# A change to a kernel

A Trainium2 kernel in raw Bass. Each change is traced through the code before it is run; then its result is given, and at the end why.

## The inputs

From the reference program:

~~~python
kernel_name = 'mk_metaformer_d1_conv_nhwc512_r4_04e763'
~~~

The reference program's inputs, by name, type and shape:

~~~text
x: float32 [4, 32, 49, 128]
L0_conv_Wq: float32 [128, 128]
L0_conv_Wk: float32 [128, 128]
L0_conv_Wv: float32 [128, 128]
L0_conv_Wp: float32 [128, 128]
L0_conv_bp: float32 [128]
L0_conv_wq: float32 []
L0_conv_wk: float32 []
L0_conv_wv: float32 []
L0_conv_wa: float32 []
L0_conv_wp: float32 []
L0_ffn_Wg: float32 [128, 8]
L0_ffn_W1: float32 [8, 128, 512]
L0_ffn_b1: float32 [8, 512]
L0_ffn_W2: float32 [8, 512, 128]
L0_ffn_b2: float32 [8, 128]
~~~

## The kernel

This version passes the check below. Parts that the changes do not touch are left out, as marked.

~~~python
from contextlib import ExitStack
import concourse.bass as bass
from concourse import mybir
ALU = mybir.AluOpType
ACT = mybir.ActivationFunctionType
# ... lines 6 to 11 stand in the diff
        self.engine, self.semaphore, self.base, self.count = engine, semaphore, 0, 0
    def mark(self, instruction):
        instruction.then_inc(self.semaphore, 1)
        self.count += 1
        return self.count
    def wait(self, mark):
        self.engine.wait_ge(self.semaphore, self.base + mark)
def metaformer_block(nc, x, Wq, Wk, Wv, Wp, bp, lif_w, Wg, W1, b1, W2, b2, out):
    T, B, N, C = x.shape
    TB = T * B
    E, _, HID = W1.shape
    HB = HID // 128
    HEADS = 8
    D = C // HEADS
    NPAD = 64
    PAIRS = TB // 2
    LN1_EPS, LN2_EPS, GATE_EPS = 1e-6, 1e-5, 1e-6
    TOK = TB * N
    TILES = TOK // 128
    R = 7
    G = TILES // R
    SB = 8
    BLOCKS = TB // SB
    BC = SB * N
    LAG = 7
    SLOTS = BLOCKS + LAG
    assert C == 128 and TB == 128 and HID % 128 == 0 and TOK % (128 * R) == 0 and N <= NPAD and BC <= 512
# ... lines 39 to 44 stand in the diff
        return W * g // BC
    def norm2_block(g):
# ... lines 47 to 53 stand in the diff
            if (norm1_slot[g] + 1 if norm1_slot[g] > -1 else -1) == slot:
                got += [("turn", 0, g, c) for c in range(2)]
        if slot + 1 < BLOCKS:
# ... lines 57 to 65 stand in the diff
                + [(1, g) for g in range(G) if norm2_slot[g] == slot])
    norm_order = [x for s in range(-1, END) for x in norms(s)]
    norm_rank = {x: i for i, x in enumerate(norm_order)}
    item_rank, ring = {}, {}
    for s in range(-1, END):
        ring[s] = ring_items(s)
        for it in ring[s]:
            item_rank[it] = len(item_rank)
    ctx = ExitStack()
    with ctx:
        def sb(name, shape, dt=F32):
            return ctx.enter_context(nc.sbuf_tensor(name, shape, dt))
        def sem(name):
            return ctx.enter_context(nc.semaphore(name))
        PS = ctx.enter_context(nc.psum_tensor("PS", [128, 8, 512], F32))
        RING, KVT_BANK, KV_BANK, Y_BANK, PERM_BANK = 0, 2, 3, 5, 7
        X = sb("X", [128, TILES, C])
        XD = sb("XD", [128, R, C])
        XN = sb("XN", [128, R, C])
        xT = sb("xT", [128, TOK])
        spikes = [sb(f"spikes{i}", [128, 3, SB, NPAD], BF16) for i in range(2)]
        H = [sb(f"H{i}", [128, SB, 4, N]) for i in range(3)]
# ... lines 88 to 91 left out
        KV = [sb(f"KV{i}", [128, 4, 2, 128], BF16) for i in range(2)]
        Y = sb("Y", [128, C, PAIRS], F16)
        HY = sb("HY", [128, N, B])
        VY = sb("VY", [128, N, B])
        ysp = [sb(f"ysp{i}", [128, B, N], BF16) for i in range(2)]
        osp = sb("osp", [128, TOK], BF16)
        shift = sb("shift", [128, 2, 304], F16)
        mask = sb("mask", [128, HEADS, D])
        identf = sb("identf", [128, 128])
        identb = sb("identb", [128, 128], BF16)
        ones = HY[:].rearrange("p n b -> p (n b)")[:, 0:608].rearrange("p (a b) -> p a b", a=2)
# ... lines 103 to 112 left out
        ln = sb("ln", [128, 2, 6, TILES])
        Wg_s = sb("Wg_s", [128, E])
        W1_s = sb("W1_s", [128, E, HID])
        W2_s = sb("W2_s", [128, E, HB, C])
# ... lines 117 to 131 stand in the diff
        ffn_in = sem("ffn_in")
        consts = sem("consts")
        dve = sem("dve_step")
# ... lines 135 to 144 left out
        xn_ready = sem("xn_ready")
        xt_turned = sem("xt_turned")
        ring_done = sem("ring_done")
        ring_copied = sem("ring_copied")
# ... lines 149 to 154 left out
        y_copied = sem("y_copied")
# ... lines 156 to 160 left out
        osp_turned = sem("osp_turned")
        res_added = sem("res_added")
# ... lines 163 to 173 stand in the diff
        PERM = [(n, min(n + 14, N)) for n in range(0, N, 14)]
        @block.sync
        def _(sp):
            for g in range(G):
                sp.dma_start(X[:, R * g:R * g + R, :], x_v[:, R * g:R * g + R, :]).then_inc(x_in[g], 16)
            sp.dma_start(W1_s[:], W1.rearrange("e c h -> c e h")).then_inc(ffn_in, 16)
            sp.dma_start(W2_s[:], W2.rearrange("e (b h) c -> h e b c", h=128)).then_inc(ffn_in, 16)
            sp.dma_start(b1r[:], b1.rearrange("e (b h) -> (e b) h", h=128)).then_inc(ffn_in, 16)
            sp.dma_start(b2b[:], b2.rearrange("e c -> (e c)").partition_broadcast(128)
                         .rearrange("p (e c) -> p e c", c=C)).then_inc(ffn_in, 16)
# ... lines 184 to 189 stand in the diff
            sp.wait_ge(stored, 16 * G)
        @block.gpsimd
        def _(pool):
            steps = Steps(pool, pools)
# ... lines 194 to 196 left out
            pool.memset(Y[:], 0.0).then_inc(consts, 1)
            steps.wait(3)
            one = ones[:, 0, 0:128]
            pool.affine_select(out=identf[:], in_=one, compare_op=ALU.is_equal, fill=0.0, base=0,
                               pattern=[[-1, 128]], channel_multiplier=1).then_inc(consts, 1)
            pool.affine_select(out=identb[:], in_=one, compare_op=ALU.is_equal, fill=0.0, base=0,
                               pattern=[[-1, 128]], channel_multiplier=1).then_inc(consts, 1)
            pool.affine_select(out=shift[:], in_=ones, compare_op=ALU.is_equal, fill=0.0, base=127,
                               pattern=[[-64, 2], [-1, 304]], channel_multiplier=1).then_inc(pools, 1)
            steps.count += 1
            steps.wait(steps.count)
            pool.memset(shift[64:128, 0, :], 0.0).then_inc(consts, 1)
            pool.memset(shift[0:64, 1, :], 0.0).then_inc(consts, 1)
            pool.wait_ge(consts, 5)
            m1 = pool.affine_select(out=mask[:], in_=ones[:, 0, 0:128].rearrange("p (h d) -> p h d", d=D),
                                    compare_op=ALU.is_ge, fill=0.0, base=0,
                                    pattern=[[-D, HEADS], [0, D]], channel_multiplier=1)
            m = steps.mark(m1)
            steps.wait(m)
            pool.affine_select(out=mask[:], in_=mask[:], compare_op=ALU.is_ge, fill=0.0, base=D - 1,
# ... lines 217 to 223 stand in the diff
                if k:
# ... lines 225 to 234 stand in the diff
                for i, w in enumerate((Wq, Wk, Wv, Wp)):
                    act.dma_start(wrow[:, i, :], w).then_inc(w_in, 16)
                act.dma_start(lw[:], lif_w.partition_broadcast(128)).then_inc(w_in, 16)
                act.dma_start(bp_c[:], bp.rearrange("(c a) -> c a", a=1)).then_inc(w_in, 16)
                act.dma_start(Wg_s[:], Wg).then_inc(w_in, 16)
            act.wait_ge(w_in, 16 * 7)
            nc.scalar.activation(sg[:], lw[:], ACT.Exp, scale=-1.0).then_inc(lw_exp, 1)
            act.wait_ge(w_turned, 1)
            nc.scalar.activation(wT[:].rearrange("p a c -> p (a c)"), PS[:, 0, :], ACT.Copy).then_inc(w_ready, 1)
            act.wait_ge(sg_ready, 1)
            def spread(phase, g):
                act.wait_ge(var_ready, norm_rank[phase, g] + 1)
                cols = slice(R * g, R * g + R)
                nc.scalar.activation(ln[:, phase, 4, cols], ln[:, phase, 3, cols], ACT.Sqrt,
                                     bias=(lneps1, lneps2)[phase][:], scale=1.0 / C).then_inc(std_ready, 1)
            def copy_item(item):
# ... lines 251 to 254 left out
                if kind == "turn":
                    k0, k1 = (R * b + x for x in CUTS[c])
                    nc.scalar.activation(xT[:, 128 * k0:128 * k1], bank[:, 0:128 * (k1 - k0)],
                                         ACT.Copy).then_inc(ring_copied, 1)
# ... lines 259 to 263 left out
                src = bank[:, 0:BC].rearrange("p (s n) -> p s n", n=N)
                if w == 3:
                    nc.scalar.activation(dst, src, ACT.Identity, scale=sg[:, 4:5],
                                         bias=bsg[:, 0:1]).then_inc(ring_copied, 1)
                else:
                    nc.scalar.activation(dst, src, ACT.Copy, scale=sg[:, w:w + 1]).then_inc(ring_copied, 1)
            def copy_kvt(i):
# ... lines 271 to 273 left out
                nc.scalar.activation(KVT[i % 2][:].rearrange("p w a c -> p (w a c)"), PS[:, KVT_BANK, :].bitcast(BF16),
                                     ACT.Copy).then_inc(kvt_copied, 1)
            def copy_y(i):
                for half in range(2):
                    act.wait_ge(y_done, 2 * i + half + 1)
                    for par in range(2):
                        rows = slice(64 * par, 64 * par + N)
                        src = PS[rows, Y_BANK + half, :].rearrange("p (i h c) -> p i h c", i=2, h=2)[:, :, par, :]
                        p0 = 4 * i + 2 * half
                        nc.scalar.activation(Y[rows, :, p0:p0 + 2].rearrange("p c i -> p i c"), src,
                                             ACT.Copy, scale=D ** -0.5).then_inc(y_copied, 1)
            def copy_perm(t):
                if t:
                    act.wait_ge(hy_used, t)
                for c, (n0, n1) in enumerate(PERM):
                    act.wait_ge(perm_done, len(PERM) * t + c + 1)
                    k = n1 - n0
# ... lines 291 to 296 stand in the diff
                        spread(*x_)
                for it in ring[slot]:
                    copy_item(it)
                if 1 <= slot <= BLOCKS:
                    copy_kvt(slot - 1)
# ... lines 302 to 325 stand in the diff
            do = steps.mark
            do(v.memset(lneps1[:], LN1_EPS))
            do(v.memset(lneps2[:], LN2_EPS))
            def chain(ins):
                steps.wait(do(ins))
# ... lines 331 to 335 left out
            v.tensor_tensor(bsg[:], bp_c[:], sg[:, 4:5], ALU.mult).then_inc(sg_ready, 1)
            def norm_stats(phase, g):
                for k in range(R * g, R * g + R):
                    last = do(v.bn_stats(stats[:, k, :], X[:, k, :]))
                steps.wait(last)
# ... lines 341 to 348 left out
                v.scalar_tensor_tensor(l[:, 3, :], l[:, 1, :], C / 4.0, l[:, 2, :], ALU.mult,
                                       ALU.add).then_inc(var_ready, 1)
            def norm_spread(phase, g):
                l = ln[:, phase, :, R * g:R * g + R]
                v.wait_ge(std_ready, norm_rank[phase, g] + 1)
                v.reciprocal(l[:, 5, :], l[:, 4, :]).then_inc(rstd_ready, 1)
            def add_residual(g):
                v.wait_ge(osp_turned, g + 1)
                rows = X[:, R * g:R * g + R, :].rearrange("p n c -> p (n c)")
                v.wait_ge(xn_ready, norm_rank[0, g] + 1)
                v.tensor_tensor(rows, PS[:, PERM_BANK, :].bitcast(BF16)[:, 0:W], rows,
                                ALU.add).then_inc(res_added, 1)
# ... lines 361 to 363 left out
            chain(v.tensor_copy(wpT[:, 0, :], WpT))
            chain(v.tensor_tensor(wres[:, 0, :], WpT, wpT[:, 0, :], ALU.subtract))
# ... lines 366 to 371 stand in the diff
            steps.wait(steps.count)
            for w, col in enumerate((0, 1, 2, 4)):
                do(v.tensor_scalar(OM[:, w, :], OM[:, w, :], osg[:, col:col + 1], None, ALU.mult))
            v.memset(VY[:], 0.0).then_inc(wp_split, 1)
            steps.wait(steps.count)
            def mask_kv(i):
# ... lines 378 to 380 left out
                src = PS[:, KV_BANK:KV_BANK + 2, :].rearrange("p h (i c) -> p h i c", i=4)
                dst = KV[i % 2][:].rearrange("p i h c -> p h i c")
                mb = mask[:].rearrange("p h d -> p (h d)").unsqueeze(1).to_broadcast([128, 8, 128])
                mb = mb.rearrange("p (h i) c -> p h i c", h=2)
                v.tensor_tensor(dst, src, mb, ALU.mult).then_inc(kv_masked, 1)
            def y_lif(t):
                v.wait_ge(perm_copied, len(PERM) * (t + 1))
                if t >= 2:
                    v.wait_ge(ring_done, item_rank["qkv", 3, BT * (t - 1) - 1, 0] + 1)
                flat = lambda a: a[:].rearrange("p n b -> p (n b)")
                chain(v.scalar_tensor_tensor(flat(HY), flat(VY), osg[:, 3:4], flat(HY), ALU.mult, ALU.add))
                v.tensor_scalar(ysp[t % 2][:].rearrange("p b n -> p n b"), HY[:], 1.0, None,
# ... lines 393 to 399 stand in the diff
                    hi = 4 if slot >= LAG else 3
                    h, cur = H[slot % 3], slice(lo, hi)
                    last = ("qkv", 3, slot - LAG, 0) if slot >= LAG else ("qkv", 2, slot, 0)
                    v.wait_ge(ring_copied, item_rank[last] + 1)
                    for st in range(SB):
# ... lines 405 to 409 left out
                        steps.wait(m)
                        m = do(v.scalar_tensor_tensor(flat(VV[:, cur, :]), flat(h[:, st, cur, :]), 1.0,
                                                      flat(h[:, st, cur, :]), ALU.is_lt, ALU.mult))
                        steps.wait(m)
# ... lines 414 to 417 left out
                        steps.wait(m)
# ... lines 419 to 425 left out
                    if slot >= LAG:
# ... lines 427 to 430 left out
                        if slot >= BLOCKS:
                            v.wait_ge(osp_ready, ob + 1)
                            v.sem_inc(block_done, 1)
                for phase, g in norms(slot):
                    if phase == 0:
                        v.wait_ge(x_ready, g + 1)
                    else:
                        add_residual(g)
# ... lines 439 to 492 stand in the diff
            pe.wait_ge(w_in, 16 * 7)
            for i in range(4):
                m = pe.transpose(PS[:, 0, i * 128:i * 128 + 128], wrow[:, i, :], identf[:])
            m.then_inc(w_turned, 1)
            pe.wait_ge(w_ready, 1)
            def ring_item(item):
                kind, w, b, c = item
                n = item_rank[item]
                bank = PS[:, RING + n % 2, :]
                if n >= 2:
# ... lines 503 to 511 stand in the diff
                        pe.sem_inc(xt_turned, 1)
                elif w < 3:
                    g = (BC * (b + 1) - 1) // W
                    pe.wait_ge(ring_copied, item_rank["turn", 0, g, 1] + 1)
                    pe.matmul(bank[:, 0:BC], wT[:, w, :], xT[:, BC * b:BC * b + BC], start=True,
                              stop=True).then_inc(ring_done, 1)
                else:
                    t = b // BT
                    pe.wait_ge(ysp_ready, t + 1)
                    src = ysp[t % 2][:, SB * (b % BT):SB * (b % BT) + SB, :].rearrange("p b n -> p (b n)")
# ... lines 522 to 524 left out
            def pair(w, p):
                p *= 2
                return spikes[p // SB % 2][:, w, p % SB:p % SB + 2, :].rearrange("p h n -> p (h n)")
# ... lines 528 to 537 left out
            def key_value(i):
# ... lines 539 to 541 left out
                for a in range(4):
                    for par in range(2):
                        rows = slice(64 * par, 64 * par + N)
                        m = pe.matmul(PS[:, KV_BANK + par, a * 128:a * 128 + 128], KVT[i % 2][rows, 0, a, :],
                                      KVT[i % 2][rows, 1, a, :], start=True, stop=True)
                m.then_inc(kv_done, 1)
            def query(i):
                pe.wait_ge(kv_masked, i + 1)
                for half in range(2):
                    if i:
                        pe.wait_ge(y_copied, 4 * (i - 1) + 2 * half + 2)
                    for a in range(2):
                        m = pe.matmul(PS[:, Y_BANK + half, a * 256:a * 256 + 256], pair(0, 4 * i + 2 * half + a),
                                      KV[i % 2][:, 2 * half + a, :, :].rearrange("p h c -> p (h c)"), start=True,
                                      stop=True)
                    m.then_inc(y_done, 1)
            perm_bank_users = [0, 0]
            def permute(t):
                pe.wait_ge(y_copied, 4 * BT * (t + 1))
# ... lines 561 to 577 left out
            def turn_out(g):
# ... lines 579 to 583 left out
                perm_bank_users[1] += 1
                for r in range(R):
                    k = R * g + r
# ... lines 587 to 592 stand in the diff
                    if phase:
                        turn_out(g)
                for it in ring[slot]:
                    ring_item(it)
                if 1 <= slot <= BLOCKS:
                    turn_kv(slot - 1)
                    key_value(slot - 1)
# ... lines 600 to 635 stand in the diff
    import numpy as np
    import concourse.bacc as bacc
    from concourse import mybir as mb
# ... lines 639 to 651 left out
~~~

## The check

Each version is built for the chip and then run in the instruction-level simulator with its race detector on. The run must end, and the outputs must be finite and agree with the reference within bounds. A version can fail by a data race, a semaphore race, a deadlock, NaN or inf, wrong values, a read of memory that it has not written, or a refusal by the build. The simulator fills memory that was never written with NaN and refuses most reads of bytes that still belong to an earlier tile.

## Change 1, to the kernel above

~~~diff
--- before.py
+++ after.py
@@ -6,6 +6,7 @@
 AX = mybir.AxisListType
 F32 = mybir.dt.float32
 BF16 = mybir.dt.bfloat16
+I32 = mybir.dt.int32
 F16 = mybir.dt.float16
 class Steps:
     def __init__(self, engine, semaphore):
@@ -39,6 +40,16 @@
     W = R * 128
     CUTS = [(0, 4), (4, R)]
     BT = BLOCKS // T
+    ROWS = 256
+    HALVES = ROWS // 128
+    CAP = TOK + ROWS
+    PIECES = 2 * TOK // ROWS + E - 1
+    PIECES += PIECES % 2
+    PAYLOAD = C + 2
+    SKIPPED = 2.0 ** 20
+    COUNTS = -(-TOK // ROWS)
+    assert 2 * TOK % ROWS == 0
+    AHEAD = 2
     x_v = x.rearrange("t b n c -> (t b n) c").rearrange("(k p) c -> p k c", p=128)
     out_v = out.rearrange("t b n c -> (t b n) c").rearrange("(k p) c -> p k c", p=128)
     def norm1_block(g):
@@ -47,7 +58,9 @@
         return (W * (g + 1) - 1) // BC
     norm1_slot = {g: norm1_block(g) - 3 for g in range(G)}
     norm2_slot = {g: norm2_block(g) + LAG + 1 for g in range(G)}
-    END = max(norm2_slot.values()) + 2
+    END = max(norm2_slot.values()) + 4
+    def gate_group(slot, behind):
+        return [g for g in range(G) if norm2_slot[g] + behind == slot]
     def ring_items(slot):
         got = []
         for g in range(G):
@@ -57,9 +70,8 @@
             got += [("qkv", w, slot + 1, 0) for w in range(3)]
         if 0 <= slot + 1 - LAG < BLOCKS:
             got.append(("qkv", 3, slot + 1 - LAG, 0))
-        for g in range(G):
-            if norm2_slot[g] + 1 == slot:
-                got += [("turn", 1, g, c) for c in range(2)]
+        for g in gate_group(slot, 1):
+            got += [("turn", 1, g, c) for c in range(2)]
         return got
     def norms(slot):
         return ([(0, g) for g in range(G) if max(norm1_slot[g], -1) == slot]
@@ -117,15 +129,48 @@
         b1r = sb("b1r", [E * HB, 128])
         b1c = sb("b1c", [128, E * HB])
         b2b = sb("b2b", [128, E, C])
-        g1 = sb("g1", [128, 6, TILES])
         rank = sb("rank", [128, E])
-        score = sb("score", [128, TILES, E])
+        score = sb("score", [128, TILES, 2])
+        XG = [sb(f"XG{i}", [128, R, PAYLOAD]) for i in range(2)]
+        pad_rows = sb("pad_rows", [128, HALVES, PAYLOAD])
+        twice_token = sb("twice_token", [128, TILES])
+        gate = sb("gate", [128, 7, R, E])
+        gate1 = sb("gate1", [128, 6, R])
+        chosen = sb("chosen", [128, R + 1, E], BF16)
+        before = sb("before", [128, 128], BF16)
+        all_ones = sb("all_ones", [128, 128], BF16)
+        filled = sb("filled", [128, E])
+        place = [sb(f"place{i}", [128, 2, R], I32) for i in range(2)]
+        upto = sb("upto", [128, E, E])
+        region = sb("region", [128, E])
+        counts_at = sb("counts_at", [128, COUNTS])
+        piece_no = sb("piece_no", [128, PIECES])
+        tally = sb("tally", [128, E, COUNTS])
+        passed = sb("passed", [128, 2, PIECES, E])
+        count1 = sb("count1", [128, 5, E])
+        piece_rank = sb("piece_rank", [128, PIECES])
+        piece_f = sb("piece_f", [128, 2, PIECES])
+        piece_expert = sb("piece_expert", [128, PIECES], I32)
+        piece_start = sb("piece_start", [128, PIECES], I32)
+        region_end = sb("region_end", [128, E], I32)
+        rows_in = [sb(f"rows_in{i}", [128, HALVES, PAYLOAD]) for i in range(2)]
+        rows_T = [sb(f"rows_T{i}", [128, ROWS]) for i in range(2)]
+        rows_out = [sb(f"rows_out{i}", [128, HALVES, C]) for i in range(2)]
+        target = [sb(f"target{i}", [128, HALVES], I32) for i in range(2)]
+        b1_now = [sb(f"b1_now{i}", [128, HB]) for i in range(2)]
         lneps1 = sb("lneps1", [128, 1])
         lneps2 = sb("lneps2", [128, 1])
         free = Y[:].rearrange("p c n -> p (c n)").bitcast(F32)
-        hid = [free[:, i * HB * 512:(i + 1) * HB * 512].rearrange("p (b c) -> p b c", b=HB) for i in range(2)]
-        gt = osp[:].bitcast(F32)[:, 0:6 * TILES * E].rearrange("p (k n e) -> p k n e", k=6, e=E)
-        XD2 = H[0][:].rearrange("p s w n -> p (s w n)")[:, 0:1024].rearrange("p (k a c) -> p k a c", k=2, c=C)
+        hid = [free[:, i * HB * ROWS:(i + 1) * HB * ROWS].rearrange("p (b c) -> p b c", b=HB) for i in range(2)]
+        w_now = [free[:, (2 + i) * HB * ROWS:(3 + i) * HB * ROWS].rearrange("p (l c) -> p l c", l=2)
+                 for i in range(2)]
+        shares = ([xT[:, i * 2 * W:(i + 1) * 2 * W] for i in range(3)]
+                  + [W1_s[:].rearrange("p e h -> p (e h)")[:, i * 2 * W:(i + 1) * 2 * W] for i in range(2)]
+                  + [W2_s[:].rearrange("p e b c -> p (e b c)")[:, i * 2 * W:(i + 1) * 2 * W] for i in range(2)])
+        shares = [a.rearrange("p (n k c) -> p n k c", k=2, c=C) for a in shares]
+        by_expert = nc.dram_tensor("by_expert", (E * CAP + ROWS, PAYLOAD), F32, kind="Internal").ap()
+        by_token = nc.dram_tensor("by_token", (2 * TOK, C), F32, kind="Internal").ap()
+        by_token_v = by_token.rearrange("(n p k) c -> p n k c", p=128, k=2)
         x_in = [sem(f"x_in{g}") for g in range(G)]
         x_ready = sem("x_ready")
         w_in = sem("w_in")
@@ -163,11 +208,26 @@
         logits_done = sem("logits_done")
         gate_in = sem("gate_in")
         gate_exp = sem("gate_exp")
-        score_ready = sem("score_ready")
+        logits_used = sem("logits_used")
+        chosen_ready = sem("chosen_ready")
+        ranked = sem("ranked")
+        place_ready = sem("place_ready")
+        scattered = [sem(f"scattered{i}") for i in range(2)]
+        pieces_ready = sem("pieces_ready")
+        padded = sem("padded")
+        piece_in = [sem(f"piece_in{i}") for i in range(2)]
+        piece_read = sem("piece_read")
+        piece_turned = sem("piece_turned")
+        piece_copied = sem("piece_copied")
+        w1_set = sem("w1_set")
+        w2_set = sem("w2_set")
+        b1_set = sem("b1_set")
         up_done = sem("up_done")
         gelu_done = sem("gelu_done")
         down_done = sem("down_done")
-        y_added = sem("y_added")
+        rows_ready = sem("rows_ready")
+        rows_sent = [sem(f"rows_sent{i}") for i in range(2)]
+        shares_in = [sem(f"shares_in{g}") for g in range(G)]
         out_ready = sem("out_ready")
         stored = sem("stored")
         block = ctx.enter_context(nc.Block())
@@ -184,6 +244,28 @@
             for g in range(G):
                 sp.wait_ge(x_in[g], 16)
                 sp.sem_inc(x_ready, 1)
+            sp.wait_ge(pieces_ready, 1)
+            pad_src = pad_rows[:]
+            for e in range(E):
+                end = sp.value_load(region_end[0:1, e:e + 1], min_val=e * CAP, max_val=e * CAP + TOK)
+                sp.dma_start(by_expert[bass.ds(end, ROWS), :].rearrange("(p a) c -> p a c", a=HALVES),
+                             pad_src).then_inc(padded, 16)
+            sp.dma_start(by_expert[E * CAP:E * CAP + ROWS, :].rearrange("(p a) c -> p a c", a=HALVES),
+                         pad_src).then_inc(padded, 16)
+            sp.wait_ge(padded, 16 * (E + 1))
+            for i in range(2):
+                sp.wait_ge(scattered[i], 16 * 2 * R * ((G + 1 - i) // 2))
+            with sp.Fori(0, PIECES // 2) as i:
+                for b in range(2):
+                    start = sp.value_load(piece_start[0:1, bass.ds(2 * i + b, 1)], min_val=0, max_val=E * CAP)
+                    sp.wait_ge(piece_read, 2 * i + b + 1)
+                    sp.dma_start(rows_in[b][:], by_expert[bass.ds(start, ROWS), :]
+                                 .rearrange("(p a) c -> p a c", a=HALVES)).then_inc(piece_in[b], 16)
+            for b in range(2):
+                sp.wait_ge(rows_sent[b], 16 * HALVES * (PIECES // 2))
+            sp.wait_ge(down_done, PIECES + AHEAD)
+            for g in range(G):
+                sp.dma_start(shares[g], by_token_v[:, R * g:R * g + R]).then_inc(shares_in[g], 16)
             for g in range(G):
                 sp.wait_ge(out_ready, g + 1)
                 sp.dma_start(out_v[:, R * g:R * g + R, :], X[:, R * g:R * g + R, :]).then_inc(stored, 16)
@@ -217,7 +299,22 @@
                                pattern=[[D, HEADS], [0, D]], channel_multiplier=-1).then_inc(consts, 1)
             pool.iota(rank[:], pattern=[[-1, E]], base=E, channel_multiplier=0,
                       allow_small_or_imprecise_dtypes=True).then_inc(consts, 1)
-            for k, (phase, g) in enumerate(norm_order):
+            pool.memset(all_ones[:], 1.0).then_inc(consts, 1)
+            pool.affine_select(out=before[:], in_=one, compare_op=ALU.is_ge, fill=0.0, base=-1,
+                               pattern=[[1, 128]], channel_multiplier=-1).then_inc(consts, 1)
+            pool.affine_select(out=upto[:], in_=ones[:, 0, 0:E * E].rearrange("p (e f) -> p e f", f=E),
+                               compare_op=ALU.is_ge, fill=0.0, base=0, pattern=[[1, E], [-1, E]],
+                               channel_multiplier=0).then_inc(consts, 1)
+            for table, pattern, channel in ((twice_token, [[256, TILES]], 2), (region, [[CAP, E]], 0),
+                                            (counts_at, [[ROWS, COUNTS]], 0), (piece_no, [[1, PIECES]], 0)):
+                pool.iota(table[:], pattern=pattern, base=0, channel_multiplier=channel,
+                          allow_small_or_imprecise_dtypes=True).then_inc(consts, 1)
+            pool.memset(chosen[:], 0.0).then_inc(consts, 1)
+            m = steps.mark(pool.memset(pad_rows[:], 0.0))
+            steps.wait(m)
+            pool.memset(pad_rows[:, :, C:C + 1], SKIPPED).then_inc(consts, 1)
+            def normalise(phase, g):
+                k = norm_rank[phase, g]
                 rows = X[:, R * g:R * g + R, :]
                 bc = lambda row: ln[:, phase, row, R * g:R * g + R].unsqueeze(2).to_broadcast([128, R, C])
                 pool.wait_ge(rstd_ready, k + 1)
@@ -225,10 +322,39 @@
                     pool.wait_ge(xn_ready, k)
                 m = steps.mark(pool.tensor_tensor(XD[:], rows, bc(0), ALU.subtract))
                 steps.wait(m)
-                if k:
-                    pool.wait_ge(xt_turned, k)
-                pool.tensor_tensor(XN[:], XD[:], bc(5), ALU.mult).then_inc(xn_ready, 1)
-        NCONST = 7
+                if phase == 0:
+                    if g:
+                        pool.wait_ge(xt_turned, max(norm_rank[0, g - 1] + 1, 1))
+                    dst = XN[:]
+                else:
+                    if g >= 2:
+                        pool.wait_ge(scattered[g % 2], 16 * 2 * R * (g // 2))
+                        pool.wait_ge(xt_turned, norm_rank[1, g - 2] + 1)
+                    m = steps.mark(pool.tensor_copy(XG[g % 2][:, :, C], twice_token[:, R * g:R * g + R]))
+                    steps.wait(m)
+                    dst = XG[g % 2][:, :, 0:C]
+                pool.tensor_tensor(dst, XD[:], bc(5), ALU.mult).then_inc(xn_ready, 1)
+            def scatter(g):
+                pool.wait_ge(place_ready, 2 * g + 2)
+                pool.wait_ge(xn_ready, norm_rank[1, g] + 1)
+                for r in range(R):
+                    for k in range(2):
+                        pool.indirect_dma_start(by_expert, bass.IndirectOffsetOnAxis(
+                            ap=place[g % 2][:, k, r:r + 1], axis=0), XG[g % 2][:, r, :], None).then_inc(scattered[g % 2], 16)
+            for slot in range(-1, END):
+                for x_ in norms(slot):
+                    normalise(*x_)
+                for g in gate_group(slot, 3):
+                    scatter(g)
+            with pool.Fori(0, PIECES // 2) as i:
+                for b in range(2):
+                    pool.wait_ge(piece_read, AHEAD + 2 * i + b + 1)
+                    pool.wait_ge(rows_ready, AHEAD + 2 * i + b + 1)
+                    for a in range(HALVES):
+                        pool.indirect_dma_start(by_token, bass.IndirectOffsetOnAxis(
+                            ap=target[b][:, a:a + 1], axis=0), rows_out[b][:, a, :], None,
+                            bounds_check=2 * TOK - 1, oob_is_err=False).then_inc(rows_sent[b], 16)
+        NCONST = 16
         @block.scalar
         def _(act):
             with nc.allow_non_contiguous_dma(reason="a column of biases"):
@@ -291,6 +417,10 @@
                     src = PS[:, PERM_BANK, 0:k * B].rearrange("p (n h j) -> p n h j", n=k, h=2)
                     dst = HY[:, n0:n1, :].rearrange("p n (j h) -> p n h j", h=2)
                     nc.scalar.activation(dst, src, ACT.Copy, scale=sg[:, 3:4]).then_inc(perm_copied, 1)
+            def gate_exponents(g):
+                act.wait_ge(gate_in, g + 1)
+                nc.scalar.activation(gate[:, 1], gate[:, 0], ACT.Exp).then_inc(gate_exp, 1)
+                nc.scalar.activation(gate1[:, 2], gate1[:, 1], ACT.Exp).then_inc(gate_exp, 1)
             for slot in range(-1, END):
                 if slot < 0:
                     for x_ in norms(slot):
@@ -302,24 +432,30 @@
                     copy_y(slot - 1)
                     if slot % BT == 0:
                         copy_perm(slot // BT - 1)
+                for g in gate_group(slot, 2):
+                    gate_exponents(g)
                 if slot >= 0:
                     for x_ in norms(slot):
                         spread(*x_)
-            act.wait_ge(gate_in, 1)
-            nc.scalar.activation(gt[:, 1], gt[:, 0], ACT.Exp).then_inc(gate_exp, 1)
-            k = 0
-            for g in range(G):
-                for c0, c1 in CUTS:
-                    for e in range(E):
-                        for hb in range(HB):
-                            act.wait_ge(up_done, k + 1)
-                            if k >= 2 * HB:
-                                act.wait_ge(down_done, k // HB - 1)
-                            cols = slice(0, 128 * (c1 - c0))
-                            nc.scalar.activation(hid[(k // HB) % 2][:, hb, cols], PS[:, hb, cols],
-                                                 ACT.Gelu, bias=b1c[:, e * HB + hb:e * HB + hb + 1]
-                                                 ).then_inc(gelu_done, 1)
-                            k += 1
+            def copy_turned(j, b):
+                act.wait_ge(piece_turned, j + 1)
+                act.wait_ge(up_done, HB * (j + 1))
+                nc.scalar.activation(rows_T[b][:], PS[:, 6 + b, 0:ROWS], ACT.Copy).then_inc(piece_copied, 1)
+            def gelu(j, b):
+                act.wait_ge(down_done, j + 1)
+                act.wait_ge(b1_set, j + 1)
+                for hb in range(HB):
+                    act.wait_ge(up_done, HB * (j + AHEAD) + hb + 1)
+                    nc.scalar.activation(hid[b][:, hb, :], PS[:, hb, b * ROWS:b * ROWS + ROWS], ACT.Gelu,
+                                         bias=b1_now[b][:, hb:hb + 1]).then_inc(gelu_done, 1)
+            copy_turned(0, 0)
+            with act.Fori(0, PIECES // 2 - 1) as i:
+                for b in range(2):
+                    copy_turned(2 * i + b + 1, 1 - b)
+                    gelu(2 * i + b, b)
+            copy_turned(PIECES - 1, 1)
+            gelu(PIECES - 2, 0)
+            gelu(PIECES - 1, 1)
         @block.vector
         def _(v):
             steps = Steps(v, dve)
@@ -366,6 +502,8 @@
             chain(v.tensor_copy(wpT[:, 1, :], wres[:, 0, :]))
             chain(v.tensor_tensor(wres[:, 1, :], wres[:, 0, :], wpT[:, 1, :], ALU.subtract))
             m = do(v.tensor_copy(wpT[:, 2, :], wres[:, 1, :]))
+            v.sem_inc(piece_read, AHEAD)
+            v.sem_inc(rows_ready, AHEAD)
             steps.wait(m)
             do(v.memset(OM[:], 1.0))
             do(v.memset(U[:], 0.0))
@@ -393,7 +531,59 @@
                                 ALU.is_ge).then_inc(ysp_ready, 1)
                 v.scalar_tensor_tensor(flat(VY), flat(HY), 1.0, flat(HY), ALU.is_lt, ALU.mult).then_inc(hy_used, 1)
                 v.wait_ge(hy_used, t + 1)
+            small = PS[:, PERM_BANK, 448:512].rearrange("p (r e) -> p r e", e=E)
+            lg = small[:, 0:R, :]
+            rk = rank[:].unsqueeze(1).to_broadcast([128, R, E])
+            bc = lambda a: a.unsqueeze(2).to_broadcast([128, R, E])
+            def choose(g):
+                d, ex, t, hit1, d2, hit2 = (gate[:, k] for k in range(6))
+                top, top2, e2, r1, r2, _ = (gate1[:, k] for k in range(6))
+                v.wait_ge(logits_done, g + 1)
+                chain(v.tensor_reduce(top, lg, AX.X, ALU.max))
+                chain(v.tensor_tensor(d, lg, bc(top), ALU.subtract))
+                chain(v.scalar_tensor_tensor(t, d, 0.0, rk, ALU.is_ge, ALU.mult))
+                chain(v.tensor_reduce(r1, t, AX.X, ALU.max))
+                if g >= 2:
+                    v.wait_ge(scattered[g % 2], 16 * 2 * R * (g // 2))
+                do(v.tensor_copy(XG[g % 2][:, :, C + 1], r1))
+                chain(v.tensor_tensor(hit1, t, bc(r1), ALU.is_equal))
+                chain(v.scalar_tensor_tensor(d2, hit1, -1e30, d, ALU.mult, ALU.add))
+                v.tensor_reduce(top2, d2, AX.X, ALU.max).then_inc(gate_in, 1)
+                v.wait_ge(gate_in, g + 1)
+                chain(v.tensor_tensor(t, d2, bc(top2), ALU.is_equal))
+                chain(v.tensor_tensor(t, t, rk, ALU.mult))
+                chain(v.tensor_reduce(r2, t, AX.X, ALU.max))
+                chain(v.tensor_tensor(hit2, t, bc(r2), ALU.is_equal))
+                v.tensor_tensor(chosen[:, 0:R, :], hit1, hit2, ALU.add).then_inc(chosen_ready, 1)
+            def rank_rows(g):
+                d, ex, t, hit1, d2, hit2, t2 = (gate[:, k] for k in range(7))
+                top, top2, e2, r1, r2, den = (gate1[:, k] for k in range(6))
+                share = score[:, R * g:R * g + R, :]
+                v.wait_ge(gate_exp, 2 * g + 2)
+                a = do(v.tensor_reduce(den, ex, AX.X, ALU.add))
+                v.wait_ge(ranked, g + 1)
+                b = do(v.tensor_tensor(t, small[:, 0:R, :], filled[:].unsqueeze(1).to_broadcast([128, R, E]),
+                                       ALU.add))
+                steps.wait(a)
+                a = do(v.scalar_tensor_tensor(den, den, GATE_EPS, e2, ALU.mult, ALU.add))
+                steps.wait(b)
+                do(v.tensor_tensor(filled[:], small[:, R, :], filled[:], ALU.add))
+                b = do(v.tensor_tensor(d2, t, hit1, ALU.mult))
+                c = do(v.tensor_tensor(t2, t, hit2, ALU.mult))
+                steps.wait(a)
+                a = do(v.tensor_scalar(den, den, 1.0, None, ALU.add))
+                if g >= 2:
+                    v.wait_ge(scattered[g % 2], 16 * 2 * R * (g // 2))
+                steps.wait(b)
+                with nc.allow_low_precision(reason="whole numbers below 2 ** 24"):
+                    v.tensor_reduce(place[g % 2][:, 0, :], d2, AX.X, ALU.add).then_inc(place_ready, 1)
+                    steps.wait(c)
+                    v.tensor_reduce(place[g % 2][:, 1, :], t2, AX.X, ALU.add).then_inc(place_ready, 1)
+                steps.wait(a)
+                chain(v.reciprocal(share[:, :, 0], den))
+                chain(v.tensor_tensor(share[:, :, 1], e2, share[:, :, 0], ALU.mult))
             v.wait_ge(consts, NCONST)
+            chain(v.tensor_copy(filled[:], region[:]))
             for slot in range(-1, END):
                 if 0 <= slot < SLOTS:
                     lo = 0 if slot < BLOCKS else 3
@@ -439,54 +629,83 @@
                     norm_stats(phase, g)
                 for x_ in norms(slot):
                     norm_spread(*x_)
-            bc = lambda a: a.unsqueeze(2).to_broadcast([128, TILES, E])
-            v.wait_ge(logits_done, 1)
-            lg = PS[:, 0, 0:TILES * E].rearrange("p (n e) -> p n e", e=E)
-            rk = rank[:].unsqueeze(1).to_broadcast([128, TILES, E])
-            chain(v.tensor_reduce(g1[:, 0, :], lg, AX.X, ALU.max))
-            v.tensor_tensor(gt[:, 0], lg, bc(g1[:, 0, :]), ALU.subtract).then_inc(gate_in, 1)
-            v.wait_ge(gate_exp, 1)
-            ex = gt[:, 1]
-            chain(v.tensor_reduce(g1[:, 1, :], ex, AX.X, ALU.add))
-            def first_largest(src, m, hit):
-                chain(v.tensor_reduce(m, src, AX.X, ALU.max))
-                chain(v.tensor_tensor(gt[:, 2], src, bc(m), ALU.is_equal))
-                chain(v.tensor_tensor(gt[:, 2], gt[:, 2], rk, ALU.mult))
-                chain(v.tensor_reduce(g1[:, 5, :], gt[:, 2], AX.X, ALU.max))
-                chain(v.tensor_tensor(hit, gt[:, 2], bc(g1[:, 5, :]), ALU.is_equal))
-            first_largest(ex, g1[:, 2, :], gt[:, 3])
-            chain(v.scalar_tensor_tensor(gt[:, 4], gt[:, 3], -2.0, ex, ALU.mult, ALU.add))
-            first_largest(gt[:, 4], g1[:, 3, :], gt[:, 5])
-            chain(v.tensor_tensor(g1[:, 2, :], g1[:, 2, :], g1[:, 3, :], ALU.add))
-            chain(v.scalar_tensor_tensor(g1[:, 2, :], g1[:, 1, :], GATE_EPS, g1[:, 2, :], ALU.mult, ALU.add))
-            chain(v.reciprocal(g1[:, 4, :], g1[:, 2, :]))
-            chain(v.tensor_tensor(gt[:, 3], gt[:, 3], gt[:, 5], ALU.add))
-            chain(v.tensor_tensor(gt[:, 4], gt[:, 3], ex, ALU.mult))
-            chain(v.tensor_tensor(score[:], gt[:, 4], bc(g1[:, 4, :]), ALU.mult))
+                for g in gate_group(slot, 3):
+                    rank_rows(g)
+                for g in gate_group(slot, 2):
+                    choose(g)
+            spread_to = lambda a, n: a.unsqueeze(1).to_broadcast([128, n, E])
+            chain(v.tensor_tensor(count1[:, 0], filled[:], region[:], ALU.subtract))
+            chain(v.tensor_tensor(tally[:], counts_at[:].unsqueeze(1).to_broadcast([128, E, COUNTS]),
+                                  count1[:, 0].unsqueeze(2).to_broadcast([128, E, COUNTS]), ALU.is_lt))
+            chain(v.tensor_reduce(count1[:, 1], tally[:], AX.X, ALU.add))
+            chain(v.tensor_tensor(tally[:, :, 0:E], upto[:], spread_to(count1[:, 1], E), ALU.mult))
+            chain(v.tensor_reduce(count1[:, 2], tally[:, :, 0:E], AX.X, ALU.add))
+            chain(v.tensor_scalar(count1[:, 3], count1[:, 1], -float(ROWS), float(CAP), ALU.mult, ALU.add))
+            chain(v.tensor_tensor(passed[:, 0], piece_no[:].unsqueeze(2).to_broadcast([128, PIECES, E]),
+                                  spread_to(count1[:, 2], PIECES), ALU.is_ge))
+            chain(v.tensor_reduce(piece_f[:, 0], passed[:, 0], AX.X, ALU.add))
+            chain(v.tensor_scalar(piece_f[:, 0], piece_f[:, 0], E - 1.0, None, ALU.min))
+            chain(v.tensor_scalar(piece_rank[:], piece_f[:, 0], -1.0, float(E), ALU.mult, ALU.add))
+            chain(v.tensor_copy(piece_expert[:], piece_f[:, 0]))
+            chain(v.tensor_tensor(passed[:, 1], passed[:, 0], spread_to(count1[:, 3], PIECES), ALU.mult))
+            chain(v.tensor_reduce(piece_f[:, 1], passed[:, 1], AX.X, ALU.add))
+            chain(v.scalar_tensor_tensor(piece_f[:, 1], piece_no[:], float(ROWS), piece_f[:, 1], ALU.mult, ALU.add))
+            chain(v.tensor_scalar(piece_start[:], piece_f[:, 1], float(E * CAP), None, ALU.min))
+            chain(v.tensor_copy(region_end[:], filled[:]))
             v.wait_ge(ffn_in, 16 * 4)
             v.wait_ge(w_turned, 2)
-            v.tensor_copy(b1c[:], PS[:, 1, 0:E * HB]).then_inc(score_ready, 1)
-            v.wait_ge(xn_ready, 2 * G)
-            k = 0
+            v.tensor_copy(b1c[:], PS[:, 1, 0:E * HB]).then_inc(pieces_ready, 1)
+            v.wait_ge(pieces_ready, 1)
+            def expert_of(j):
+                return v.value_load(piece_expert[0:1, bass.ds(j, 1)], min_val=0, max_val=E - 1)
+            def set_w1(j, b, e):
+                v.wait_ge(up_done, HB * (j + 1))
+                v.tensor_copy(w_now[b][:, 0, :], W1_s[:].rearrange("p e h -> p (e h)")[:, bass.ds(e * HID, HID)]
+                              ).then_inc(w1_set, 1)
+            def set_w2(j, b, e):
+                v.wait_ge(down_done, j + 1)
+                v.tensor_copy(b1_now[b][:], b1c[:, bass.ds(e * HB, HB)]).then_inc(b1_set, 1)
+                v.tensor_copy(w_now[b][:, 1, :],
+                              W2_s[:].rearrange("p e b c -> p (e b c)")[:, bass.ds(e * HB * C, HB * C)]
+                              ).then_inc(w2_set, 1)
+            def set_target(j, b, i):
+                v.wait_ge(piece_turned, j + 1)
+                v.wait_ge(rows_sent[b], 16 * HALVES * i)
+                v.scalar_tensor_tensor(target[b][:], rows_in[b][:, :, C + 1], piece_rank[:, bass.ds(j, 1)],
+                                       rows_in[b][:, :, C], ALU.not_equal, ALU.add).then_inc(piece_read, 1)
+            def add_b2(j, b, i):
+                e = expert_of(j)
+                v.wait_ge(down_done, AHEAD + j + 1)
+                v.wait_ge(rows_sent[b], 16 * HALVES * i)
+                b2_e = b2b[:].rearrange("p e c -> p (e c)")[:, bass.ds(e * C, C)]
+                v.tensor_tensor(rows_out[b][:], PS[:, 4 + b, 0:ROWS].rearrange("p (a c) -> p a c", a=HALVES),
+                                b2_e.unsqueeze(1).to_broadcast([128, HALVES, C]), ALU.add).then_inc(rows_ready, 1)
+            for j in range(2):
+                e = expert_of(j)
+                set_w1(j, j, e)
+                set_w2(j, j, e)
+                set_target(j, j, 0)
+            with v.Fori(0, PIECES // 2 - 1) as i:
+                for b in range(2):
+                    e = expert_of(2 * i + b + 2)
+                    set_w1(2 * i + b + 2, b, e)
+                    add_b2(2 * i + b, b, i)
+                    set_w2(2 * i + b + 2, b, e)
+                    set_target(2 * i + b + 2, b, i + 1)
+            for b in range(2):
+                add_b2(PIECES - 2 + b, b, PIECES // 2 - 1)
             for g in range(G):
-                for c0, c1 in CUTS:
-                    for e in range(E):
-                        v.wait_ge(down_done, k + 1)
-                        for c in range(c1 - c0):
-                            n = R * g + c0 + c
-                            sc = score[:, n, e:e + 1]
-                            m = do(v.scalar_tensor_tensor(XD2[:, k % 2, c, :], b2b[:, e, :], sc, X[:, n, :],
-                                                          ALU.mult, ALU.add))
-                        steps.wait(m)
-                        for c in range(c1 - c0):
-                            n = R * g + c0 + c
-                            sc = score[:, n, e:e + 1]
-                            m = do(v.scalar_tensor_tensor(X[:, n, :], PS[:, 4 + k % 2, c * 128:c * 128 + 128], sc,
-                                                          XD2[:, k % 2, c, :], ALU.mult, ALU.add))
-                        steps.wait(m)
-                        v.sem_inc(y_added, 1)
-                        k += 1
-                v.sem_inc(out_ready, 1)
+                v.wait_ge(shares_in[g], 16)
+                for k in range(2):
+                    for r in range(R):
+                        n = R * g + r
+                        m = v.scalar_tensor_tensor(X[:, n, :], shares[g][:, r, k, :], score[:, n, k:k + 1], X[:, n, :],
+                                                   ALU.mult, ALU.add)
+                        if k == 0:
+                            do(m)
+                    if k == 0:
+                        steps.wait(steps.count)
+                m.then_inc(out_ready, 1)
         @block.tensor
         def _(pe):
             pe.wait_ge(consts, NCONST)
@@ -503,9 +722,10 @@
                     pe.wait_ge(ring_copied, n - 1)
                 if kind == "turn":
                     k0, k1 = CUTS[c]
+                    src = XG[b % 2] if w else XN
                     pe.wait_ge(xn_ready, norm_rank[w, b] + 1)
                     for r in range(k0, k1):
-                        m = pe.transpose(bank[:, (r - k0) * 128:(r - k0) * 128 + 128], XN[:, r, :], identf[:])
+                        m = pe.transpose(bank[:, (r - k0) * 128:(r - k0) * 128 + 128], src[:, r, 0:C], identf[:])
                     m.then_inc(ring_done, 1)
                     if c:
                         pe.wait_ge(ring_done, n + 1)
@@ -587,6 +807,24 @@
                     m = pe.transpose(PS[:, PERM_BANK, :].bitcast(BF16)[:, r * 128:r * 128 + 128],
                                      osp[:, k * 128:k * 128 + 128], identb[:])
                 m.then_inc(osp_turned, 1)
+            small = PS[:, PERM_BANK, 448:512].rearrange("p (r e) -> p r e", e=E)
+            def logits(g):
+                pe.wait_ge(ring_copied, item_rank["turn", 1, g, 1] + 1)
+                if g:
+                    pe.wait_ge(place_ready, 2 * g)
+                for r in range(R):
+                    n = R * g + r
+                    m = pe.matmul(small[:, r, :], xT[:, n * 128:n * 128 + 128], Wg_s[:], start=True, stop=True)
+                m.then_inc(logits_done, 1)
+            def count_before(g):
+                pe.wait_ge(chosen_ready, g + 1)
+                pe.matmul(small, before[:], chosen[:], start=True, stop=False)
+                for r in range(R):
+                    m = pe.matmul(small[:, r + 1:R + 1, :], all_ones[:],
+                                  chosen[:, r:r + 1, :].to_broadcast([128, R - r, E]), start=False, stop=(r == R - 1))
+                m.then_inc(ranked, 1)
+            pe.sem_inc(up_done, AHEAD * HB)
+            pe.sem_inc(down_done, AHEAD)
             pe.wait_ge(wp_split, 1)
             for slot in range(-1, END):
                 for phase, g in norms(slot):
@@ -600,36 +838,44 @@
                     query(slot - 1)
                     if slot % BT == 0:
                         permute(slot // BT - 1)
+                for g in gate_group(slot, 3):
+                    count_before(g)
+                for g in gate_group(slot, 1):
+                    logits(g)
             pe.wait_ge(ffn_in, 16 * 4)
             pe.wait_ge(ring_copied, len(item_rank))
             pe.transpose(PS[:, 1, 0:E * HB], b1r[:], identf[0:E * HB, 0:E * HB]).then_inc(w_turned, 1)
-            for n in range(TILES):
-                m = pe.matmul(PS[:, 0, n * E:n * E + E], xT[:, n * 128:n * 128 + 128], Wg_s[:], start=True, stop=True)
-            m.then_inc(logits_done, 1)
-            def up(k, g, c0, c1, e):
-                src = xT[:, 128 * (R * g + c0):128 * (R * g + c1)]
+            def turn_piece(j, b, i):
+                pe.wait_ge(piece_in[b], 16 * (i + 1))
+                for a in range(HALVES):
+                    m = pe.transpose(PS[:, 6 + b, a * 128:a * 128 + 128], rows_in[b][:, a, 0:C], identf[:])
+                m.then_inc(piece_turned, 1)
+            def up(j, b):
+                pe.wait_ge(w1_set, j + 1)
+                pe.wait_ge(piece_copied, j + 1)
                 for hb in range(HB):
-                    if k:
-                        pe.wait_ge(gelu_done, HB * (k - 1) + hb + 1)
-                    pe.matmul(PS[:, hb, 0:128 * (c1 - c0)], W1_s[:, e, hb * 128:hb * 128 + 128], src, start=True,
-                              stop=True).then_inc(up_done, 1)
-            def down(k, g, c0, c1, e):
-                pe.wait_ge(gelu_done, HB * (k + 1))
-                if k >= 2:
-                    pe.wait_ge(y_added, k - 1)
-                for c in range(c1 - c0):
+                    pe.matmul(PS[:, hb, b * ROWS:b * ROWS + ROWS], w_now[b][:, 0, hb * 128:hb * 128 + 128],
+                              rows_T[b][:], start=True, stop=True).then_inc(up_done, 1)
+            def down(j, b):
+                pe.wait_ge(w2_set, j + 1)
+                pe.wait_ge(rows_ready, j + 1)
+                pe.wait_ge(gelu_done, HB * (j + 1))
+                for a in range(HALVES):
                     for hb in range(HB):
-                        m = pe.matmul(PS[:, 4 + k % 2, c * 128:c * 128 + 128],
-                                      hid[k % 2][:, hb, c * 128:c * 128 + 128], W2_s[:, e, hb, :],
-                                      start=(hb == 0), stop=(hb == HB - 1))
+                        m = pe.matmul(PS[:, 4 + b, a * 128:a * 128 + 128], hid[b][:, hb, a * 128:a * 128 + 128],
+                                      w_now[b][:, 1, hb * C:hb * C + C], start=(hb == 0), stop=(hb == HB - 1))
                 m.then_inc(down_done, 1)
-            pe.wait_ge(score_ready, 1)
-            items = [(g, c0, c1, e) for g in range(G) for c0, c1 in CUTS for e in range(E)]
-            for k, it in enumerate(items):
-                up(k, *it)
-                if k:
-                    down(k - 1, *items[k - 1])
-            down(len(items) - 1, *items[-1])
+            turn_piece(0, 0, 0)
+            turn_piece(1, 1, 0)
+            up(0, 0)
+            with pe.Fori(0, PIECES // 2 - 1) as i:
+                for b in range(2):
+                    turn_piece(2 * i + b + 2, b, i + 1)
+                    up(2 * i + b + 1, 1 - b)
+                    down(2 * i + b, b)
+            up(PIECES - 1, 1)
+            down(PIECES - 2, 0)
+            down(PIECES - 1, 1)
 _INS = ["x", "L0_conv_Wq", "L0_conv_Wk", "L0_conv_Wv", "L0_conv_Wp", "L0_conv_bp", "lif_w", "L0_ffn_Wg",
         "L0_ffn_W1", "L0_ffn_b1", "L0_ffn_W2", "L0_ffn_b2"]
 def kernel(**inputs):
~~~

### Trace

1. Diff, in order.
- Constants: ROWS, CAP, PIECES; END grows by two; `gate_group` added; turn(1) items stay one slot behind norm 2.
- Buffers: `XG`, gate tables, `place`, piece tables, `rows_in/T/out`, `target`. `hid` and `w_now` sit in Y; `shares` sit in xT, W1_s and W2_s. DRAM gains `by_expert` and `by_token`.
- Semaphores: the scattered, piece, w-set, row and share families.
- SP: pads, a piece-load loop, share loads, stores.
- Pool: more constants (NCONST 16), `normalise`, `scatter`, a loop of indirect stores.
- ACT: gate exponents, `copy_turned`, `gelu`.
- DVE: `choose`, `rank_rows`, piece arithmetic, weight copies, `add_b2`, final sum.
- PE: `logits` and `count_before` in bank 7, columns 448:512; then `turn_piece` (banks 6, 7), `up` (banks 0 to 3), `down` (banks 4, 5).

2. Sizes. The assertions fit N=49: TOK=6272, TILES=49, G=7, BC=392, BLOCKS=16. E=8 makes `small` 8 by 8, HB=4 gives four up banks, and T=4, B=32 fits `PERM`. PIECES = 49+7 = 56. Y holds 4096 fp32 per partition; `hid` takes 2 × 1024 and `w_now` 2 × 1024, an exact fit. The shares fit: 3 × 1792 in 6272, then 2 × 1792 in 4096 twice. The SBUF total cannot be formed because allocations are left out.

3. Is XG overwritten too early? norm2_slot is 10, 12, 14, 17, 19, 21, 23, and scatters fall at 13, 15, 17, 20, 22, 24, 26; END is 27. `normalise(1,2)` at slot 14 waits `scattered[0]` ≥ 224, which is the 14 DMAs of scatter(0), issued at slot 13. The last, g=6 at slot 23, waits 672: scatters 0, 2 and 4, with scatter(4) at 22. The PE reader is covered by `xt_turned`. The DVE column C+1 waits on the same `scattered` count. No early overwrite and no cycle.

4. Do the ranks come out right? `before` is one for m > p. The first matmul starts over all 64 columns, and the following ones add row r to rows r+1 to 7. Row 7 of `chosen` was set to zero and gives the group totals. The start flag clears bits over the bank, as the Trainium skill's PSUM page states, but these matmuls run without another group between them. `filled` starts at `region`, so places are expert bases plus counts.

5. Are unwritten DRAM rows read? A region holds up to TOK rows and `region_end` receives 256 pad rows, inside CAP = TOK+256. A piece runs at most 255 rows past its end. Idle pieces clamp to E*CAP, which the extra pad covers. SP waits `padded` and both `scattered` totals, 16·14·4=896 and 16·14·3=672. Pad rows carry 2^20 and fall to the bounds check. Written before read.

6. Bank 7 during the slots. Columns 448:512 are disjoint from permute and `turn_out`, which use 0:448, but the bank is the same. Slot 17 has both `turn_out(3)` and `count_before(2)` on PE. `count_before(2)` waits only `chosen_ready` 3, from DVE slot 16. DVE slot 17 reads bank 7 in `add_residual(3)`. One ring item stands between the two PE calls, and its printed waits, on `ring_copied` and `ysp_ready`, reach ACT and DVE's `y_lif` rather than `res_added`. No printed line orders the read with the write; some wait lines of `turn_out` are left out, but they precede the turn whose result is read. This is a probable bank hazard.

7. Piece pipeline, counts. PE first adds 8 to `up_done` and 2 to `down_done`; DVE adds 2 to `piece_read` and `rows_ready`.
- Start: SP loads pieces 0 and 1 on `piece_read` ≥ 1, 2. `turn_piece(0)`, `turn_piece(1)`; `set_w1(0)` needs `up_done` 4; `copy_turned(0)` needs 4; `up(0)` takes `up_done` to 12.
- i=0, b=0: `turn_piece(2)` needs SP's load on `piece_read` ≥ 3, which `set_target(0)` gives. `up(1)` needs `w1_set` 2 and `piece_copied` 2; `down(0)` needs `gelu_done` 4.
- Middle, j=28: `copy_turned(28)` waits `up_done` 116 = 8+108, that is up(26) finished, so `rows_T[0]` is free.
- Last: `up(55)`, `down(54)`, `down(55)`; SP waits `down_done` 58 = 56+2.
Every wait can be met, so no deadlock appears.

8. Do the piece buffers turn over safely? `set_w2(j)` waits `down_done` j+1, meaning down(j-2). `gelu(j)` waits the same for `hid[b]`. `add_b2` and `set_target` wait `rows_sent[b]` for the earlier piece. `down(j)` waits `rows_ready` j+1, so bank 4+b has been emptied. Bank 6+b was read before `up(j-2)` through `piece_copied`. These close.

9. Can PE write an up bank while ACT reads it? Writer: `pe.matmul(PS[:, hb, b * ROWS:b * ROWS + ROWS], ...)`. Reader: `gelu` on `PS[:, hb, b * ROWS:b * ROWS + ROWS]`. Both parities share bank hb: b=0 holds columns 0:256, b=1 holds 256:512, one 2 KiB bank.
- First trip: ACT runs `copy_turned(1, 1)`, raising `piece_copied` to 2, then `gelu(0, 0)`, whose first read needs `up_done` 9. PE runs `up(1, 1)` after `piece_copied` ≥ 2 and `w1_set` ≥ 2, both satisfiable before the first gelu. It then writes bank 0 columns 256:512 with no wait on `gelu_done`.
- The removed code had, under `if k:`, `pe.wait_ge(gelu_done, HB * (k - 1) + hb + 1)` before each up matmul from the second item on. The new `up` has none; `gelu_done` appears only in `down`, after `up(1)`.
- Middle: `up(29)` precedes `down(28)` on PE, and `gelu(28)` reads banks 0 to 3 meanwhile. `down(27)` earlier only proves gelu(27) finished.
- Last: `up(55)` precedes `down(54)`, so gelu(54) is unordered with it.
The byte ranges are disjoint, yet the Trainium skill's PSUM page says TensorE writing and ScalarE reading one bank and quadrant collide even at disjoint columns, with wrong data and an error. Its rule is to guard by bank and quadrant. All 128 partitions are used on both sides.

10. Remaining places. The final sum waits `shares_in[g]`; the k=1 pass waits for the k=0 writes through `steps.wait(steps.count)`. `by_token` is loaded only after both `rows_sent` totals, 16·2·28=896. The DVE reader of bank 1 (`b1c`) finishes before `pieces_ready`, which leads to every piece. These hold.

11. Weighing. Step 9 recurs for nearly every piece and comes from a lost wait, visible in the printed lines. Step 6 is an earlier possible instance of the same kind. Values, counts and DRAM coverage trace clean. The expected first failure is an unordered PSUM bank access by PE against ACT or DVE; the remaining doubt is whether the detector judges by bank or only by overlapping bytes.

Verdict before the run: it fails with a data race (chance of passing: 30 in 100).

### Result

The version deadlocked.

~~~text
DeadlockException: Deadlock detected!
simulate(): machine quiescent with 21 timeline(s) still parked — deadlock:
  core 0 I-1068: parked on SemWait { wait: SyncWait { sync_type: semaphore, id: 141, ant_name: Some("gate_in"), wait_mode: sem_ge_imm, wait_value: Some(1), wait_reg: None }, receive_overhead_ns: 8 }
  core 0 I-2228: parked on SemWait { wait: SyncWait { sync_type: semaphore, id: 120, ant_name: Some("std_ready"), wait_mode: sem_ge_imm, wait_value: Some(9), wait_reg: None }, receive_overhead_ns: 7 }
[cut]
~~~

## Trying a fix

No trace step found this. The message parks one timeline on `gate_in` at 1 and another on `std_ready` at 9; the rest is cut. Norm item (1, 1) has rank 8, so `norm_spread(1, 1)` waits for `std_ready` 9 on DVE in slot 12. ACT supplies it in `spread(1, 1)`, but the added call `gate_exponents(0)`, also slot 12, stands before it and waits for `gate_in` 1. DVE supplies that in `choose(0)`, after `norm_spread(1, 1)`. The two engines wait for each other. Slots 14, 19, 21 and 23 pair `choose` with a later norm alike. A repair must give both engines one order. Placing `gate_exponents` after `spread` matches DVE, covers all five slots and keeps the norm chain first.

~~~diff
--- before.py
+++ after.py
@@ -433,9 +433,9 @@
                     if slot % BT == 0:
                         copy_perm(slot // BT - 1)
-                for g in gate_group(slot, 2):
-                    gate_exponents(g)
                 if slot >= 0:
                     for x_ in norms(slot):
                         spread(*x_)
+                for g in gate_group(slot, 2):
+                    gate_exponents(g)
             def copy_turned(j, b):
                 act.wait_ge(piece_turned, j + 1)
~~~

`spread(1, 1)` now needs only `var_ready` 9, which DVE gives before its own wait; `choose(0)` then raises `gate_in`. `rank_rows(0)` needs `gate_exp` 2 only in slot 13, so no new cycle shows. No count or buffer changes. The main risk is a fault the deadlock hid: the PSUM bank sharing of steps 6 and 9, if the detector judges by bank, or a fault in the piece loops. That leaves the outcome near even. Chance of passing: 57 in 100.

The patched version failed with a data race.

~~~text
PsumBankConflict: PSUM bank conflict (core 0): DVE READ(PS) and the earlier PE WRITE(PS) both use PSUM bank 7, partitions 0-31, and nothing orders them: the earlier instruction is PE instruction #1675 and engine DVE is only synchronized with PE instructions through #1585. Two engines may not access one 2048-byte PSUM bank within the same 32-partition quadrant at the same time, reads included and whether or not their bytes overlap (here partitions 0-127 on PE and 0-127 on DVE): the bank is one single-ported RAM per partition and the hardware does not arbitrate. On trn2 the NEFF runs to completion and NRT reports TRAINIUM_NC_ERROR_TYPE_PSUM_COLLISION (NRT_EXEC_COMPLETED_WITH_ERR, code 1004), a colliding read can return corrupted data and a colliding Activation or DVE write is mostly dropped; measured for every pairing of a PE write, an Activation read or write and a DVE read or write in one block, clean across quadrants and across banks. Order the two with a semaphore wait, or put them on different banks. (neuron-cc's scheduler fences such pairs, in a pass concourse does not run; Tile 
~~~

### A second try, on top of the first

The run shows the cycle broken; the bank fault it hid now appears. Steps 6 and 9 named this kind. The message orders DVE's bank 7 read behind PE only through #1585, while PE #1675 wrote it; its end is cut. Its place is slot 16: `choose(2)` reads `small` after `logits(2)` of slot 15, but `permute(3)` writes the bank between and `copy_perm(3)` reads it. The bank needs one user at a time. For that, `choose` can directly follow `logits`, with PE waiting for `chosen_ready` before `turn_out` or `permute`, and gate matmuls waiting for `res_added` and `perm_copied`. Step 9's slip in banks 0 to 3 needs a `gelu_done` wait in `up`. No bank is spare as they are used here, so ordering is the cure tried.

~~~diff
--- before.py
+++ after.py
@@ -632,5 +632,5 @@
                 for g in gate_group(slot, 3):
                     rank_rows(g)
-                for g in gate_group(slot, 2):
+                for g in gate_group(slot, 1):
                     choose(g)
             spread_to = lambda a, n: a.unsqueeze(1).to_broadcast([128, n, E])
@@ -828,4 +828,6 @@
             pe.wait_ge(wp_split, 1)
             for slot in range(-1, END):
+                for g in gate_group(slot, 2):
+                    pe.wait_ge(chosen_ready, g + 1)
                 for phase, g in norms(slot):
                     if phase:
@@ -839,4 +841,7 @@
                     if slot % BT == 0:
                         permute(slot // BT - 1)
+                if gate_group(slot, 3) or gate_group(slot, 1):
+                    pe.wait_ge(res_added, perm_bank_users[1])
+                    pe.wait_ge(perm_copied, len(PERM) * (min(slot, BLOCKS) // BT))
                 for g in gate_group(slot, 3):
                     count_before(g)
@@ -853,4 +858,5 @@
             def up(j, b):
                 pe.wait_ge(w1_set, j + 1)
+                pe.wait_ge(gelu_done, HB * j)
                 pe.wait_ge(piece_copied, j + 1)
                 for hb in range(HB):
~~~

`choose(g)` now reads right after `logits(g)`, and in slot 13 both engines handle item 0 before item 1. PE waits on DVE only for earlier slots or for residuals already due. `up(j)` needs only `gelu(j - 1)`, whose inputs, `down(j - 3)` included, precede it, so no cycle shows. The risk lies in left-out calls within a slot, chiefly those of `mask_kv` and `y_lif`, and in faults of the piece phase that has not yet run. Chance of passing: 70 in 100.

The patched version passed the check.

The pass confirms the four hunks together, on top of the first patch, not each hunk; it was not run on a chip. It cures the fault: `HB * j` is coarser than needed, since a wait per `hb` would leave overlap between `up` and `gelu`. "PE waits on DVE only for earlier slots" is false: in slot 13 `logits(1)` waits for `rank_rows(0)`. `up` also needs `w1_set` and `piece_copied`.

## Why change 1 failed

Two in-order streams with crossed waits decide the first fault, and the rule comes from the code. Before the change the gate work stood after the slot loop, so no gate wait could stand in front of a norm. A chip would hang as well; the Trainium skill's page on debugging hangs lists unsatisfiable semaphore waits as a cause.

The second fault rests on the bank rule, printed in the run's message and cited in step 9: two engines need an order on a bank and quadrant even for disjoint bytes. Earlier, the gate logits went to bank 0 after the slots, once every ring copy was done.

The trace in hindsight. Step 7 ran only the piece pipeline by hand. No step walked ACT against DVE through a gate slot, although step 1 named `gate exponents` and `choose`. Step 3's "no cycle" covered only `scattered` and `xt_turned`, yet its slot list already held what was needed: adding two to 10 gives 12, where a gate call meets a norm. Step 7's "no deadlock appears" holds for the piece waits alone. Step 11 then kept no doubt about a deadlock and expected a bank race first.

The second run bore out step 6's kind of fault in bank 7, though its message does not name the slot. It also settled step 11's doubt: the detector judges by bank, whether or not bytes overlap. No run reported step 9's missing guard. It is real by the code and the bank rule of step 9, and the patched version adds the `gelu_done` wait to `up`.

To carry over. When a change adds a new producer and consumer to a slotted schedule, write out each engine's order within a slot that also holds older handshakes, and check that no engine waits on the new semaphore before giving the increment its partner needs first. Then do the same for each PSUM bank the new work shares, ordering every pair of engines that share a bank and a 32-partition quadrant, whether or not their bytes overlap.
